# PSUM bank plan of the attention pass: transposed probabilities share the score banks, projections rotate over the freed banks

A Trainium2 kernel in raw Bass, reviewed for correctness before it was run.

## The reference

~~~python
import numpy as np
import jax
import jax.numpy as jnp
def _softmax(x, axis=-1):
    return jax.nn.softmax(x, axis=axis)
def _gelu(x):
    return jax.nn.gelu(x, approximate=True)
def _silu(x):
    return jax.nn.silu(x)
def _sigmoid(x):
    return jax.nn.sigmoid(x)
def _layernorm(x, axis=-1, eps=1e-05):
    m = jnp.mean(x, axis=axis, keepdims=True)
    v = jnp.var(x, axis=axis, keepdims=True)
    return (x - m) / jnp.sqrt(v + eps)
def _scatter_add(tgt, idx, src, axis=0):
    return tgt.at[idx].add(src)
def _segment_sum(src, seg, n):
    return jax.ops.segment_sum(src, seg, n)
kernel_name = 'mk_adj_resnorm_d2_adj_r2_d04b25'
def setup_inputs(seed: int=0):
    np.random.seed(seed)
    _w = jnp.asarray
    def _rec_inputs():
        import jax
        import jax.numpy as jnp
        _gk = jax.random.key(seed)
        x = -0.0001538 + 1 * jax.random.normal(jax.random.fold_in(_gk, 1), (64, 128, 384), jnp.float32)
        _a = jax.random.bernoulli(jax.random.fold_in(_gk, 2), 0.125, (64, 128, 128))
        _a = jnp.logical_or(_a, jnp.swapaxes(_a, -1, -2))
        _a = jnp.logical_or(_a, jnp.eye(128, dtype=bool))
        _af = _a.astype(jnp.float32)
        _af = _af * jax.random.uniform(jax.random.fold_in(_gk, 3), (64, 128, 128), jnp.float32, 0.05, 4.42607)
        adj = _af
        return (x, adj)
    x, adj = _rec_inputs()
    def _L0_gnn_setup():
        import jax, jax.numpy as jnp
        import numpy as np
        NUM_HEADS = 12
        HIDDEN = 384
        HEAD = HIDDEN // NUM_HEADS
        SCALE = HIDDEN ** (-0.5)
        key = jax.random.key(seed)
        ks = jax.random.split(key, 8)
        B, N = (16, 256)
        std = HIDDEN ** (-0.5)
        return {'x': jax.random.normal(ks[0], (B, N, HIDDEN), dtype=jnp.float32), 'encoding_bias': jax.random.normal(ks[1], (B, N, N), dtype=jnp.float32), 'Wq': jax.random.normal(ks[2], (HIDDEN, HIDDEN), dtype=jnp.float32) * std, 'Wk': jax.random.normal(ks[3], (HIDDEN, HIDDEN), dtype=jnp.float32) * std, 'Wv': jax.random.normal(ks[4], (HIDDEN, HIDDEN), dtype=jnp.float32) * std, 'bv': jax.random.normal(ks[5], (HIDDEN,), dtype=jnp.float32) * 0.01, 'Wo': jax.random.normal(ks[6], (HIDDEN, HIDDEN), dtype=jnp.float32) * std, 'bo': jax.random.normal(ks[7], (HIDDEN,), dtype=jnp.float32) * 0.01}
    _L0_gnn_all = _L0_gnn_setup()
    _L0_gnn_in = {k: v for k, v in _L0_gnn_all.items() if k in ('Wq', 'Wk', 'Wv', 'bv', 'Wo', 'bo')}
    del _L0_gnn_all
    def _L1_gnn_setup():
        import jax, jax.numpy as jnp
        import numpy as np
        D_MODEL = 384
        NHEADS = 8
        D_FF = 1536
        B, N = (8, 512)
        EPS = 1e-06
        def _rmsnorm(x, alpha, gamma):
            x = x * jax.lax.rsqrt(jnp.mean(x * x, axis=-1, keepdims=True) + EPS)
            return alpha * x + gamma
        key = jax.random.key(seed)
        ks = jax.random.split(key, 10)
        d, f = (D_MODEL, D_FF)
        s = 1.0 / np.sqrt(d)
        inp = {'x': jax.random.normal(ks[0], (B, N, d), dtype=jnp.float32), 'attn_bias': jax.random.normal(ks[1], (B, N, N), dtype=jnp.float32), 'wq': jax.random.normal(ks[2], (d, d), dtype=jnp.float32) * s, 'bq': jnp.zeros((d,), jnp.float32), 'wk': jax.random.normal(ks[3], (d, d), dtype=jnp.float32) * s, 'bk': jnp.zeros((d,), jnp.float32), 'wv': jax.random.normal(ks[4], (d, d), dtype=jnp.float32) * s, 'bv': jnp.zeros((d,), jnp.float32), 'wo': jax.random.normal(ks[5], (d, d), dtype=jnp.float32) * s, 'bo': jnp.zeros((d,), jnp.float32), 'w1': jax.random.normal(ks[6], (d, f), dtype=jnp.float32) * s, 'b1': jnp.zeros((f,), jnp.float32), 'w2': jax.random.normal(ks[7], (f, d), dtype=jnp.float32) * (1.0 / np.sqrt(f)), 'b2': jnp.zeros((d,), jnp.float32), 'alpha1': jnp.ones((d,), jnp.float32), 'gamma1': jnp.ones((d,), jnp.float32), 'alpha2': jnp.ones((d,), jnp.float32), 'gamma2': jnp.ones((d,), jnp.float32)}
        return inp
    _L1_gnn_all = _L1_gnn_setup()
    _L1_gnn_in = {k: v for k, v in _L1_gnn_all.items() if k in ('wq', 'bq', 'wk', 'bk', 'wv', 'bv', 'wo', 'bo', 'w1', 'b1', 'w2', 'b2', 'alpha1', 'gamma1', 'alpha2', 'gamma2')}
    del _L1_gnn_all
    return {'x': x, 'adj': adj, 'L0_gnn_Wq': _L0_gnn_in['Wq'], 'L0_gnn_Wk': _L0_gnn_in['Wk'], 'L0_gnn_Wv': _L0_gnn_in['Wv'], 'L0_gnn_bv': _L0_gnn_in['bv'], 'L0_gnn_Wo': _L0_gnn_in['Wo'], 'L0_gnn_bo': _L0_gnn_in['bo'], 'L1_gnn_wq': _L1_gnn_in['wq'], 'L1_gnn_bq': _L1_gnn_in['bq'], 'L1_gnn_wk': _L1_gnn_in['wk'], 'L1_gnn_bk': _L1_gnn_in['bk'], 'L1_gnn_wv': _L1_gnn_in['wv'], 'L1_gnn_bv': _L1_gnn_in['bv'], 'L1_gnn_wo': _L1_gnn_in['wo'], 'L1_gnn_bo': _L1_gnn_in['bo'], 'L1_gnn_w1': _L1_gnn_in['w1'], 'L1_gnn_b1': _L1_gnn_in['b1'], 'L1_gnn_w2': _L1_gnn_in['w2'], 'L1_gnn_b2': _L1_gnn_in['b2'], 'L1_gnn_alpha1': _L1_gnn_in['alpha1'], 'L1_gnn_gamma1': _L1_gnn_in['gamma1'], 'L1_gnn_alpha2': _L1_gnn_in['alpha2'], 'L1_gnn_gamma2': _L1_gnn_in['gamma2']}
def reference(x, adj, L0_gnn_Wq, L0_gnn_Wk, L0_gnn_Wv, L0_gnn_bv, L0_gnn_Wo, L0_gnn_bo, L1_gnn_wq, L1_gnn_bq, L1_gnn_wk, L1_gnn_bk, L1_gnn_wv, L1_gnn_bv, L1_gnn_wo, L1_gnn_bo, L1_gnn_w1, L1_gnn_b1, L1_gnn_w2, L1_gnn_b2, L1_gnn_alpha1, L1_gnn_gamma1, L1_gnn_alpha2, L1_gnn_gamma2):
    import jax
    import jax.numpy as jnp
    def _L0_gnn_ref(x, encoding_bias, Wq, Wk, Wv, bv, Wo, bo):
        import jax, jax.numpy as jnp
        import numpy as np
        NUM_HEADS = 12
        HIDDEN = 384
        HEAD = HIDDEN // NUM_HEADS
        SCALE = HIDDEN ** (-0.5)
        B, N, _ = x.shape
        q = (x @ Wq.T).reshape(B, N, NUM_HEADS, HEAD)
        k = (x @ Wk.T).reshape(B, N, NUM_HEADS, HEAD)
        v = (x @ Wv.T + bv).reshape(B, N, NUM_HEADS, HEAD)
        a = jnp.einsum('bnhd,bmhd->bhnm', q, k) * SCALE + encoding_bias[:, None, :, :]
        pad_mask = jnp.all(a == 0, axis=-1)
        a = jnp.where(pad_mask[..., None], -jnp.inf, a)
        a = jax.nn.softmax(a, axis=-1)
        a = jnp.nan_to_num(a)
        o = jnp.einsum('bhnm,bmhd->bnhd', a, v).reshape(B, N, HIDDEN)
        return o @ Wo.T + bo
    def _L1_gnn_ref(x, attn_bias, wq, bq, wk, bk, wv, bv, wo, bo, w1, b1, w2, b2, alpha1, gamma1, alpha2, gamma2):
        import jax, jax.numpy as jnp
        import numpy as np
        D_MODEL = 384
        NHEADS = 8
        D_FF = 1536
        B, N = (8, 512)
        EPS = 1e-06
        def _rmsnorm(x, alpha, gamma):
            x = x * jax.lax.rsqrt(jnp.mean(x * x, axis=-1, keepdims=True) + EPS)
            return alpha * x + gamma
        b, n, d = x.shape
        h = NHEADS
        dh = d // h
        scaling = dh ** (-0.5)
        def split_heads(t):
            return t.reshape(b, n, h, dh).transpose(0, 2, 1, 3)
        q = split_heads(x @ wq + bq)
        k = split_heads(x @ wk + bk)
        v = split_heads(x @ wv + bv)
        scores = jnp.einsum('bhqd,bhkd->bhqk', q, k) * scaling
        scores = scores + attn_bias[:, None, :, :]
        attn = jax.nn.softmax(scores, axis=-1)
        ctx = jnp.einsum('bhij,bhjd->bhid', attn, v)
        ctx = ctx.transpose(0, 2, 1, 3).reshape(b, n, d)
        attn_out = ctx @ wo + bo
        x = _rmsnorm(x + attn_out, alpha1, gamma1)
        ff = jax.nn.silu(x @ w1 + b1) @ w2 + b2
        x = _rmsnorm(x + ff, alpha2, gamma2)
        return x
    x = _layernorm(x + _L0_gnn_ref(x, adj, L0_gnn_Wq, L0_gnn_Wk, L0_gnn_Wv, L0_gnn_bv, L0_gnn_Wo, L0_gnn_bo), axis=-1)
    x = _layernorm(x + _L1_gnn_ref(x, adj, L1_gnn_wq, L1_gnn_bq, L1_gnn_wk, L1_gnn_bk, L1_gnn_wv, L1_gnn_bv, L1_gnn_wo, L1_gnn_bo, L1_gnn_w1, L1_gnn_b1, L1_gnn_w2, L1_gnn_b2, L1_gnn_alpha1, L1_gnn_gamma1, L1_gnn_alpha2, L1_gnn_gamma2), axis=-1)
    return x
_drawn_inputs = setup_inputs
def setup_inputs(seed=0):
    import zlib
    import numpy as np
    out = dict(_drawn_inputs(seed))
    spreads = {'L1_gnn_bq': (0.0, 0.8),
     'L1_gnn_bk': (0.0, 0.8),
     'L1_gnn_bv': (0.0, 0.1),
     'L1_gnn_bo': (0.0, 0.1),
     'L1_gnn_b1': (0.0, 0.329),
     'L1_gnn_b2': (0.0, 0.1),
     'L1_gnn_alpha1': (1.0, 0.2),
     'L1_gnn_gamma1': (1.0, 0.2),
     'L1_gnn_alpha2': (1.0, 0.2),
     'L1_gnn_gamma2': (1.0, 0.2)}
    factors = {'L0_gnn_bv': 5.101, 'L0_gnn_bo': 5.889}
    for name, (base, spread) in spreads.items():
        noise = np.random.default_rng([zlib.crc32(name.encode()), seed]).standard_normal(out[name].shape)
        drawn = base * np.exp(spread * noise) if base else spread * noise
        out[name] = jnp.asarray(drawn.astype(out[name].dtype))
    for name, factor in factors.items():
        out[name] = (out[name] * factor).astype(out[name].dtype)
    return out
~~~

## The kernel before

This version passed the check below.

Parts that the change does not touch are left out, as marked.

~~~python
from contextlib import ExitStack
import concourse.bass as bass
from concourse import mybir
F32 = mybir.dt.float32
F32R = mybir.dt.float32r
ALU = mybir.AluOpType
ACT = mybir.ActivationFunctionType
AX = mybir.AxisListType
P = 128
D = 384
DC = D // P
G = 4
TOK = G * P
HIGH, LOW = 0, 1
PARTS = [(HIGH, HIGH), (HIGH, LOW), (LOW, HIGH)]
LOWEST = -3.4028234663852886e38
LN_EPS = 1e-5
RMS_EPS = 1e-6
def at_least(eng, sem, value):
    if isinstance(value, int) and value <= 0:
        return
    eng.wait_ge(sem, value)
def at_least_apart(eng, sem, value, passed):
    if isinstance(value, int):
        at_least(eng, sem, value)
    else:
# ... lines 27 to 36 left out
def attention_pass(nc, tag, x_in, xT_in, adj_in, wq_in, wk_in, wv_in, wo_in, bq_in, bk_in, bv_in, bo_in,
                   alpha_in, gamma_in, out, heads, masked,
                   x_nat, x_loaded, x_ahead, ahead, stored, stored_before):
    B = x_in.shape[0]
    TILES = B // G
    DH = D // heads
    SCALE = float(D if masked else DH) ** -0.5
    HB = 4
    NB = heads // HB
    DHP = 32 if DH == 32 else 64
    OC = heads * DHP // P
    HPC = P // DHP
    blocks = []
    for c in range(DC):
        for h in range(heads):
            r0, r1 = max(h * DH, c * P), min((h + 1) * DH, (c + 1) * P)
            if r0 < r1:
                blocks.append((c, h, r0 - c * P, r1 - r0))
    NBLK = len(blocks)
# ... lines 56 to 64 left out
    XS = 0 if given else DC
    USE = {"X": 0, "K": XS, "Q": XS + DC, "V": XS + 2 * DC}
    USES = XS + 2 * DC + G
    HIGHS = XS + 2 * DC
    XP = 2 if given else 1
    with ExitStack() as ctx:
        def sb(name, shape, dt=F32):
            return ctx.enter_context(nc.sbuf_tensor(f"{tag}_{name}", shape, dt))
        def sem(name):
            return ctx.enter_context(nc.semaphore(f"{tag}_{name}"))
# ... lines 75 to 96 left out
        probs = sb("probs", [P, 2, heads, P])
        pT = sb("pT", [P, max(heads, OC * 3), P])
        oT = sb("oT", [P, 2, OC, P], F32R)
        y = sb("y", [P, 2, D])
        o_nat = sb("o_nat", [P, 2, D])
        row_max = sb("row_max", [P, 2, heads])
        neg_max = sb("neg_max", [P, 2, heads])
        row_abs = sb("row_abs", [P, 2, heads])
        row_sum = sb("row_sum", [P, 2, heads])
        inv_sum = sb("inv_sum", [P, 2, heads])
        weight = sb("weight", [P, 2, heads])
        stats = sb("stats", [P, 6])
        mean_var = sb("mean_var", [P, 2, 2])
        scalars = sb("scalars", [P, 4])
        minus_half = sb("minus_half", [P, 1])
        bank = ctx.enter_context(nc.psum_tensor(f"{tag}_bank", [P, 8, 512], F32))
        s_bank = bank[:, 0:NB, :]
        t_bank = bank[:, 3:5, :]
        j_bank = bank[:, 5:7, :]
        o_bank = bank[:, 7, :]
        w_loaded = [sem(f"w_loaded{i}") for i in range(4)]
        vectors_loaded = sem("vectors_loaded")
        bias_scaled = sem("bias_scaled")
        blk_zeroed = sem("blk_zeroed")
        zeroed = sem("zeroed")
        const_made = sem("const_made")
        w_high = sem("w_high")
        w_low = sem("w_low")
        xT_staged = [sem(f"xT_staged{i}") for i in range(2)]
        xT_loaded = [sem(f"xT_loaded{i}") for i in range(2)]
        xT_high = sem("xT_high")
        xT_low = sem("xT_low")
        adj_loaded = [sem(f"adj_loaded{i}") for i in range(2)]
        k_blk_loaded = [sem(f"k_blk_loaded{i}") for i in range(2)]
# ... lines 131 to 136 left out
        exp_done = sem("exp_done")
        pT_ready = sem("pT_ready")
        o_high_done = sem("o_high_done")
        j_done = sem("j_done")
        s_read = sem("s_read")
        neg_max_ready = sem("neg_max_ready")
        abs_done = sem("abs_done")
# ... lines 144 to 160 left out
        stage = [probs[:, :, :, :].rearrange("p a h k -> p (a h k)")[:, 0:DC * D].rearrange("p (c d) -> p c d", c=DC),
                 second[:, 0:DC * D].rearrange("p (c d) -> p c d", c=DC),
                 v[:, :, :, :, :].rearrange("p a g h d -> p (a g h d)")[:, 0:DC * D].rearrange("p (c d) -> p c d", c=DC),
                 pT[:, :, :].rearrange("p h k -> p (h k)")[:, 0:OC * D].rearrange("p (c d) -> p c d", c=OC)]
        FIRST = [("X", c) for c in range(XS)] + [(k, c) for k in "KQ" for c in range(DC)] + [("V", g) for g in range(G)]
        if given:
            EARLY = [[], [], [], []]
            BEFORE = [[("K", 0)], [("K", 2)], [("Q", 1), ("Q", 2)], [("V", 1)]]
            AFTER = [[("K", 1)], [("Q", 0)], [("V", 0)], [("V", 2), ("V", 3)]]
            EXPS = [{"start": 10, "pT": 12}] * G
        else:
            EARLY = [[("X", 0), ("X", 1)], [], [], []]
            BEFORE = [[("X", 2)], [("K", 2), ("Q", 0)], [("Q", 2), ("V", 0)], [("V", 2)]]
            AFTER = [[("K", 0), ("K", 1)], [("Q", 1)], [("V", 1)], [("V", 3)]]
            EXPS = [{("X", 1): 4, "pT": 8, ("K", 0): 12}, {"start": 5, ("K", 2): 9, "pT": 12},
                    {"start": 5, ("Q", 2): 8, "pT": 12}, {"start": 4, "pT": 12}]
        is_last = lambda t: isinstance(t, int) and t == TILES - 1
        block = ctx.enter_context(nc.Block())
        weights = [(stage[0], wk_in, w_qkv[1], 1.0), (stage[1], wq_in, w_qkv[0], SCALE),
                   (stage[2], wv_in, w_qkv[2], 1.0), (stage[3], wo_in, w_o, 1.0)]
        W_READY = {"K": 1, "Q": 2, "V": 3, "O": 4}
# ... lines 182 to 186 left out
        def _(sp):
# ... lines 188 to 195 left out
            def load_xT(t, p, c):
                at_least_apart(sp, xT_low, (t + 2) * DC + c - 1, sp_passed)
                if c == 0:
                    at_least_apart(sp, j_ready, (t + 1) * USES, sp_passed)
                sp.dma_start(xT_raw[:, (p * DC + c) % 2, :], xT_v[bass.ds(t + 2, 1), :, c].rearrange("a p n -> p (a n)")).then_inc(xT_loaded[(p * DC + c) % 2], 16)
            def load_adj(t, p):
                sp.dma_start(adj[:, p, :, :], adj_v[bass.ds(t, 1)].rearrange("a p g d -> p (a g) d")).then_inc(adj_loaded[p], 16)
            def load_k_blk(t, p, g):
                n = t * G + g
                at_least_apart(sp, high_done, t * HIGHS + USE["Q"], sp_passed)
                at_least_apart(sp, j_done, t * USES + USE["Q"], sp_passed)
                at_least_apart(sp, s_ready, (n - 1) * NB, sp_passed)
                if DH == 32:
                    for j in range(HB):
# ... lines 210 to 227 left out
            load_w(1)
            for dst, src in columns:
                with nc.allow_non_contiguous_dma(reason="bias columns, 384 elements once"):
                    sp.dma_start(dst[:, :], src.rearrange("(c p) -> p c", p=P)).then_inc(vectors_loaded, 16)
            for dst, src in vectors:
                sp.dma_start(dst[:, :], src.rearrange("(a d) -> a d", a=1).to_broadcast([P, D])).then_inc(vectors_loaded, 16)
            load_w(2)
            load_adj(0, 0)
# ... lines 236 to 258 left out
            def tile(t, pair, p):
                for g in range(G):
                    if not (is_last(t) and g >= 2):
                        load_k_blk(t + (g + 2) // G, (p + (g + 2) // G) % 2, (g + 2) % G)
                    if is_last(t) and g == 2:
                        sp.wait_ge(xb_ready, (TILES - 1) * G)
                        for i in range(2):
                            sp.wait_ge(stored[i], 16 * (TILES - 1) * G // 2)
                        for dst, src, loaded in ahead:
                            sp.dma_start(dst, src).then_inc(loaded, 16)
                    more = not (isinstance(t, int) and t >= TILES - 2)
                    if g < DC and more and given:
                        load_xT(t, p, g)
                    if g == 3 and more:
                        at_least_apart(sp, xb_ready, (t + 1) * G, sp_passed)
                        load_x(t + 2, p)
                    if g == 3 and more:
                        at_least_apart(sp, s_read, (t * G + G) * NB, sp_passed)
                        load_adj(t + 2, p)
                    if g >= 2:
                        store(t, g - 2)
                    elif not (isinstance(t, int) and t == 0):
                        store(t - 1, g + 2)
            walk_tiles(sp, TILES, tile)
            store(TILES - 1, 2)
            store(TILES - 1, 3)
        @block.tensor
        def _(pe):
            def free_j(u):
                at_least(pe, j_done, u - 1)
            def have_xT(t):
                if given:
                    at_least(pe, xT_low, (t + 1) * DC)
                else:
                    at_least(pe, j_done, t * USES + XS)
            def project(t, pair, p, kind, i):
                u = t * USES + USE[kind] + i
                dst = j_bank[:, (p * USES + USE[kind] + i) % 2, :]
                if kind == "X":
                    if i == 0:
                        at_least(pe, x_loaded[p], 16 * (pair + 1))
                    free_j(u)
                    for g in range(G):
                        mm = pe.transpose(dst[:, g * P:(g + 1) * P], x_nat[:, p, g, i * P:(i + 1) * P], ident[:, :])
                elif kind in "QK":
                    have_xT(t)
                    free_j(u)
                    w = w_qkv["QK".index(kind)]
                    todo = [(c, a, b) for c in range(DC) for a, b in PARTS]
                    for k, (c, a, b) in enumerate(todo):
                        mm = pe.matmul(dst, w[:, a, c, i * P:(i + 1) * P], xT[:, p % XP, b, c, :],
                                       start=k == 0, stop=k == len(todo) - 1)
                else:
                    have_xT(t)
                    free_j(u)
                    todo = [(c, a, b) for c in range(DC) for a, b in PARTS]
                    for k, (c, a, b) in enumerate(todo):
                        mm = pe.matmul(dst[:, 0:D], xT[:, p % XP, a, c, i * P:(i + 1) * P], w_qkv[2][:, b, c, :],
                                       start=k == 0, stop=k == len(todo) - 1)
                mm.then_inc(j_ready, 1)
            def score(t, p, g):
                n = t * G + g
                at_least(pe, k_blk_loaded[g % 2], 16 * (HB if DH == 32 else NBLK) * (t * 2 + g // 2 + 1))
                at_least(pe, j_done, t * USES + USE["V"])
                for b in range(NB):
                    mine = [r for r in runs if r[3] // HB == b]
                    at_least(pe, s_read, (n - 1) * NB + b + 1)
                    for k, (c, i, m, h) in enumerate(mine):
                        for a, part in enumerate(PARTS):
                            col = (h % HB) * P
                            mm = pe.matmul(s_bank[:, b, col:col + m * P], qT[:, p, part[0], c, g * P:(g + 1) * P],
                                           k_blk[:, g % 2, part[1], i:i + m, :],
                                           start=k == 0 and a == 0, stop=k == len(mine) - 1 and a == 2,
                                           skip_group_check=len(mine) > 1)
                    mm.then_inc(s_ready, 1)
            def turn(t, g, banks):
                n = t * G + g
                for q in banks:
                    at_least(pe, probs_ready, n * NB + q + 1)
                    at_least(pe, pT_ready, n * NB + q - 1)
                    for j in range(HB):
                        mm = pe.transpose(t_bank[:, (NB * g + q) % 2, j * P:(j + 1) * P],
                                          probs[:, g % 2, q * HB + j, :], ident[:, :])
                    mm.then_inc(t_ready, 1)
            def attend(t, p, g):
                n = t * G + g
                at_least(pe, j_done, t * USES + USE["V"] + g + 1)
                at_least(pe, y_ready, n)
                for h in range(heads):
                    if h % HB == 0:
                        at_least(pe, pT_ready, n * NB + h // HB + 1)
                    r = (h % HPC) * DHP
                    c = h // HPC
                    mm = pe.matmul(o_bank[r:r + DHP, c * P:(c + 1) * P], v[:, p, g, h, :], pT[:, h, :],
                                   start=True, stop=True)
                mm.then_inc(pv_ready, 1)
            def output(t, g):
                n = t * G + g
                if isinstance(t, int) and t == 0 and g == 0:
                    pe.wait_ge(w_low, W_READY["O"])
                at_least(pe, o_low_done, n + 1)
                todo = [(c, a, b) for c in range(OC) for a, b in PARTS]
                for k, (c, a, b) in enumerate(todo):
                    mm = pe.matmul(o_bank[:, 0:D], oT[:, a, c, :], w_o[:, b, c, :],
                                   start=k == 0, stop=k == len(todo) - 1)
                mm.then_inc(op_ready, 1)
            pe.wait_ge(const_made, 2)
            for kind, i in FIRST:
# ... lines 367 to 371 left out
            def tile(t, pair, p):
                for g in range(G):
                    last = is_last(t)
                    if g < G - 1:
                        score(t, p, g + 1)
                    elif not last:
                        score(t + 1, 1 - p, 0)
                    if not last:
                        for kind, i in EARLY[g]:
                            project(t + 1, pair + p, 1 - p, kind, i)
                    if g > 0:
                        output(t, g - 1)
                    elif not (isinstance(t, int) and t == 0):
                        output(t - 1, G - 1)
                    if not last:
                        for kind, i in BEFORE[g]:
                            project(t + 1, pair + p, 1 - p, kind, i)
                    turn(t, g, range(0, 2))
                    if not last:
                        for kind, i in AFTER[g]:
                            project(t + 1, pair + p, 1 - p, kind, i)
                    turn(t, g, range(2, NB))
                    attend(t, p, g)
            walk_tiles(pe, TILES, tile)
            output(TILES - 1, G - 1)
        @block.scalar
        def _(act):
            def high_w(i):
                st, _, dst, scale = weights[i]
                act.wait_ge(w_loaded[i], 16 * (n_wo if i == 3 else 1))
                act.activation(dst[:, HIGH, :, :], st, ACT.Copy, scale=scale).then_inc(w_high, 1)
            def high(t, p, kind, i):
                at_least(act, j_ready, t * USES + USE[kind] + i + 1)
                src = j_bank[:, (p * USES + USE[kind] + i) % 2, :]
                if kind == "X":
                    op = act.activation(xT[:, 0, HIGH, i, :], src, ACT.Copy)
                else:
                    dst = (qT if kind == "Q" else kT)[:, p, HIGH, i, :]
                    if biased:
                        op = act.activation(dst, src, ACT.Identity, bias=(bqs_c if kind == "Q" else bk_c)[:, i:i + 1])
                    else:
                        op = act.activation(dst, src, ACT.Copy)
                op.then_inc(high_done, 1)
            def exp(t, g, h):
                n = t * G + g
                if h % HB == 0:
                    at_least(act, neg_max_ready, n * NB + h // HB + 1)
                if h == 0:
                    at_least(act, t_ready, (n - 1) * NB)
                op = act.activation(probs[:, g % 2, h, :], scores[:, h, :], ACT.Exp,
                                    bias=neg_max[:, g % 2, h:h + 1], accum_out=row_sum[:, g % 2, h:h + 1])
                if h % HB == HB - 1:
                    op.then_inc(exp_done, 1)
            def copy_pT(t, g, q):
                n = t * G + g
                at_least(act, t_ready, n * NB + q + 1)
                act.activation(pT[:, q * HB:(q + 1) * HB, :].rearrange("p h k -> p (h k)"),
                               t_bank[:, (NB * g + q) % 2, :], ACT.Copy).then_inc(pT_ready, 1)
            def high_o(t, g):
                at_least(act, pv_ready, t * G + g + 1)
                act.activation(oT[:, HIGH, :, :].rearrange("p c k -> p (c k)"), o_bank[:, 0:OC * P],
                               ACT.Copy).then_inc(o_high_done, 1)
            def high_xT(pair, p, c):
                k = p * DC + c
                at_least(act, xT_loaded[k % 2], 16 * (pair * DC + k // 2 + 1))
                act.activation(xT[:, p, HIGH, c, :], xT_raw[:, k % 2, :], ACT.Copy).then_inc(xT_high, 1)
            def high_staged(i, c):
                act.wait_ge(xT_staged[i], 16)
                act.activation(xT[:, i, HIGH, c, :], x_nat[:, i, :, :].rearrange("p g d -> p (g d)")[:, c * TOK:(c + 1) * TOK],
                               ACT.Copy).then_inc(xT_high, 1)
            if given:
                high_w(0)
            for c in range(DC):
# ... lines 445 to 451 left out
            if biased:
                act.wait_ge(vectors_loaded, 16 * n_vectors)
                act.activation(bqs_c[:, :], bq_c[:, :], ACT.Copy, scale=SCALE).then_inc(bias_scaled, 1)
                act.wait_ge(bias_scaled, 1)
            for kind, i in FIRST:
# ... lines 457 to 466 left out
            def tile(t, pair, p):
                for g in range(G):
                    last = is_last(t)
                    nt, ng = (t, g + 1) if g < G - 1 else (t + 1, 0)
                    done = 0
                    def exps(mark):
                        nonlocal done
                        if not (last and g == G - 1):
                            upto = heads * EXPS[g].get(mark, 0) // 12
                            for h in range(done, upto):
                                exp(nt, ng, h)
                            done = max(done, upto)
                    def highs(uses):
                        for kind, i in uses:
                            if kind != "V" and not last:
                                high(t + 1, 1 - p, kind, i)
                            exps((kind, i))
                    if given and g > 0 and not (isinstance(t, int) and t >= TILES - 2):
                        high_xT(pair, p, g - 1)
                    exps("start")
                    highs(EARLY[g] + BEFORE[g])
                    for q in range(0, 2):
                        copy_pT(t, g, q)
                    exps("pT")
                    for q in range(2, NB):
                        copy_pT(t, g, q)
                    exps("pT end")
                    highs(AFTER[g])
                    high_o(t, g)
            walk_tiles(act, TILES, tile)
        @block.vector
        def _(dve):
            dve.memset(minus_half[:, :], -0.5).then_inc(zeroed, 1)
            if DHP != DH:
                dve.memset(stage[3], 0.0).then_inc(zeroed, 1)
            def low_w(i):
                st, _, dst, scale = weights[i]
                dve.wait_ge(w_high, i + 1)
                dve.scalar_tensor_tensor(out=dst[:, LOW, :, :], in0=st, scalar=scale,
                                         in1=dst[:, HIGH, :, :].bitcast(F32), op0=ALU.mult,
                                         op1=ALU.subtract).then_inc(w_low, 1)
            def evacuate(t, p, kind, i):
                u = t * USES + USE[kind] + i
                src = j_bank[:, (p * USES + USE[kind] + i) % 2, :]
                if kind == "V":
                    at_least(dve, j_ready, u + 1)
                    op = dve.tensor_tensor(v[:, p, i, :, 0:DH], src[:, 0:D].rearrange("p (h d) -> p h d", h=heads),
                                           bv_b[:, :].rearrange("p (h d) -> p h d", h=heads), ALU.add)
                else:
                    at_least(dve, high_done, t * HIGHS + USE[kind] + i + 1)
                    if kind == "X":
                        dst, hi = xT[:, 0, LOW, i, :], xT[:, 0, HIGH, i, :]
                    else:
                        k = qT if kind == "Q" else kT
                        dst, hi = k[:, p, LOW, i, :], k[:, p, HIGH, i, :]
                    if biased and kind != "X":
                        op = dve.scalar_tensor_tensor(out=dst, in0=src, scalar=(bqs_c if kind == "Q" else bk_c)[:, i:i + 1],
                                                      in1=hi.bitcast(F32), op0=ALU.add, op1=ALU.subtract)
                    else:
                        op = dve.tensor_tensor(dst, src, hi.bitcast(F32), ALU.subtract)
                op.then_inc(j_done, 1)
            def add_adjacency(t, pair, p, g):
                n = t * G + g
                if g == 0:
                    at_least(dve, adj_loaded[p], 16 * (pair + 1))
                at_least(dve, exp_done, n * NB)
                if masked:
                    at_least(dve, abs_done, n)
                for h in range(heads):
                    if h % HB == 0:
                        at_least_apart(dve, s_ready, n * NB + h // HB + 1, dve_passed)
                    op = dve.tensor_tensor_reduce(out=scores[:, h, :], in0=s_bank[:, h // HB, (h % HB) * P:(h % HB + 1) * P],
                                                  in1=adj[:, p, g, :], scale=1.0, scalar=LOWEST, op0=ALU.add,
                                                  op1=ALU.max, accum_out=row_max[:, g % 2, h:h + 1])
                    if h % HB == HB - 1:
                        op.then_inc(s_read, 1)
                    if h % HB == HB - 1:
                        q = h // HB
                        at_least(dve, s_read, n * NB + q + 1)
                        dve.tensor_scalar(neg_max[:, g % 2, q * HB:(q + 1) * HB], row_max[:, g % 2, q * HB:(q + 1) * HB],
                                          -1.0, None, ALU.mult).then_inc(neg_max_ready, 1)
            def largest(t, g):
                dve.tensor_reduce(row_abs[:, g % 2, :], scores[:, :, :], AX.X, ALU.max,
                                  apply_absolute_value=True).then_inc(abs_done, 1)
            def weigh(t, g):
                n = t * G + g
                at_least(dve, exp_done, (n + 1) * NB)
                dst = inv_sum if masked else weight
                dve.reciprocal(dst[:, g % 2, :], row_sum[:, g % 2, :]).then_inc(inv_ready if masked else weight_ready, 1)
                if masked:
                    at_least(dve, inv_ready, n + 1)
# ... lines 558 to 609 left out
            def tile(t, pair, p):
                for g in range(G):
                    last = is_last(t)
                    final = last and g == G - 1
                    nt, npair, np_, ng = (t, pair, p, g + 1) if g < G - 1 else (t + 1, pair + p, 1 - p, 0)
                    if not final:
                        add_adjacency(nt, npair, np_, ng)
                    if not last:
                        for kind, i in EARLY[g]:
                            evacuate(t + 1, 1 - p, kind, i)
                    if g > 0:
                        residual(t, p, g - 1)
                        moments(t, g - 1)
                    elif not (isinstance(t, int) and t == 0):
                        residual(t - 1, 1 - p, G - 1)
                    if not last:
                        for kind, i in BEFORE[g]:
                            evacuate(t + 1, 1 - p, kind, i)
                    if g == 0 and not (isinstance(t, int) and t == 0):
                        moments(t - 1, G - 1)
                    if masked and not final:
                        largest(nt, ng)
                    if not final and given:
                        weigh(nt, ng)
                    if not last:
                        for kind, i in AFTER[g]:
                            evacuate(t + 1, 1 - p, kind, i)
# ... lines 637 to 643 left out
        def _(pool):
# ... lines 645 to 652 left out
            STEPS = 5 if rms else 3
# ... lines 654 to 659 left out
            def normalise(t, g):
                n = t * G + g
                at_least(pool, weight_ready, n + 1)
                for q in range(NB):
                    hs = slice(q * HB, (q + 1) * HB)
                    pool.tensor_tensor(probs[:, g % 2, hs, :], probs[:, g % 2, hs, :],
# ... lines 666 to 701 left out
            def tile(t, pair, p):
                for g in range(G):
                    if g > 0:
                        finish(t, g - 1)
                    elif not (isinstance(t, int) and t == 0):
                        finish(t - 1, G - 1)
                    if g < G - 1:
                        normalise(t, g + 1)
                        add_bo(t, pair, p, g + 1)
                    elif not is_last(t):
                        normalise(t + 1, 0)
                        add_bo(t + 1, pair + p, 1 - p, 0)
                    if given and g > 0 and not (isinstance(t, int) and t >= TILES - 2):
                        low_xT(t, p, g - 1)
            walk_tiles(pool, TILES, tile)
            finish(TILES - 1, G - 1)
def feed_forward_pass(nc, x_in, h_in, w1_in, b1_in, w2_in, b2_in, alpha_in, gamma_in, out,
                      x_nat, h_nat, h_loaded, first_piece, first_loaded, stored_before):
    TILES = x_in.shape[0] // G
    FF = w1_in.shape[1]
    FC = FF // P
    LAG = 2
    TURN = 6
    RING = 3
    with ExitStack() as ctx:
        def sb(name, shape, dt=F32):
            return ctx.enter_context(nc.sbuf_tensor(f"ff_{name}", shape, dt))
        def sem(name):
            return ctx.enter_context(nc.semaphore(f"ff_{name}"))
# ... lines 731 to 749 left out
        bank = ctx.enter_context(nc.psum_tensor("ff_bank", [P, 8, 512], F32))
        f_bank = bank[:, 0:2, :]
        x_bank = bank[:, 2:4, :]
        y_bank = bank[:, 4:8, :]
        b1_loaded = sem("b1_loaded")
        vectors_loaded = sem("vectors_loaded")
# ... lines 756 to 785 left out
        block = ctx.enter_context(nc.Block())
        is_last = lambda t: isinstance(t, int) and t == TILES - 1
        PC = D // P
        PIECES = 2 * FC // PC
# ... lines 790 to 796 left out
        for i in range(PIECES):
            k = (i // 2) * PC
            if i % 2 == 0:
                part, src = w1[:, :, :, k * P:(k + PC) * P], w1_v[:, :, k * P:(k + PC) * P]
            else:
                part, src = w2[:, :, k:k + PC, :], w2_v[:, k:k + PC, :]
            pieces.append((stages[i % len(stages)], part, src))
        w_loaded = [first_loaded] + [sem(f"w_loaded{i}") for i in range(1, PIECES)]
        SPLIT = [-1, -1] + [PC * (i // 2 - 1) + i % 2 for i in range(2, PIECES)]
        vectors = [(b2_b, b2_in), (gamma_b, gamma_in), (alpha_b, alpha_in)]
        @block.sync
        def _(sp):
            def load_piece(i):
                if i >= len(stages):
                    sp.wait_ge(w_low, i - len(stages) + 1)
                st, _, src = pieces[i]
                sp.dma_start(st, src).then_inc(w_loaded[i], 16)
            def load_x(t):
                sp.dma_start(x_nat[:, :, :], x_v[bass.ds(t, 1)].rearrange("a p g d -> p (a g) d")).then_inc(x_loaded, 16)
            with nc.allow_non_contiguous_dma(reason="bias column, 1536 elements once"):
                sp.dma_start(b1_c[:, :], b1_in.rearrange("(c p) -> p c", p=P)).then_inc(b1_loaded, 16)
            for i in range(1, 4):
                load_piece(i)
            for dst, src in vectors:
                sp.dma_start(dst[:, :], src.rearrange("(a d) -> a d", a=1).to_broadcast([P, D])).then_inc(vectors_loaded, 16)
            for done in stored_before:
                sp.wait_ge(done, 16 * TILES * G // 2)
# ... lines 824 to 829 left out
            def tile(t, pair, p):
                if not is_last(t):
                    at_least_apart(sp, hT_psum, (t + 1) * DC, sp_passed)
                    at_least_apart(sp, sums_ready, 2 * (t + 1), sp_passed)
                    load(t + 1)
                if not (isinstance(t, int) and t == 0):
                    at_least_apart(sp, fin_ready, t * G, sp_passed)
                    sp.dma_start(out_v[bass.ds(t - 1, 1)].rearrange("a p g d -> p (a g) d"), o_nat[:, :, :]).then_inc(stored, 16)
# ... lines 838 to 842 left out
        def _(pe):
            def turn(t, p, c):
                if c == 0:
                    at_least(pe, h_loaded, 16 * (t + 1))
                at_least(pe, hT_low, t * DC + c - 1)
                for g in range(G):
                    mm = pe.transpose(x_bank[:, (p + c) % 2, g * P:(g + 1) * P], h_nat[:, g, c * P:(c + 1) * P], ident[:, :])
                mm.then_inc(hT_psum, 1)
            def first(t, p, m):
                if m == 0:
                    at_least(pe, hT_low, (t + 1) * DC)
                if isinstance(t, int) and t == 0 and m % PC == 0:
                    pe.wait_ge(w_low, 2 * (m // PC) + 1)
                at_least(pe, silu_done, t * FC + m - 1)
                todo = [(c, a, b) for c in range(DC) for a, b in PARTS]
                for k, (c, a, b) in enumerate(todo):
                    mm = pe.matmul(f_bank[:, m % 2, :], w1[:, a, c, m * P:(m + 1) * P], hT[:, p, b, c, :],
                                   start=k == 0, stop=k == len(todo) - 1)
                mm.then_inc(f_ready, 1)
            def second(t, m):
                at_least(pe, g_low, t * FC + m + 1)
                if isinstance(t, int) and t == 0 and m % PC == 0:
                    pe.wait_ge(w_low, 2 * (m // PC) + 2)
                for g in range(G):
                    if m == 0:
                        at_least(pe, y_ready, (t - 1) * G + g + 1)
                    for k, (a, b) in enumerate(PARTS):
                        mm = pe.matmul(y_bank[:, g, 0:D], gT[:, m % RING, a, g * P:(g + 1) * P], w2[:, b, m, :],
                                       start=m == 0 and k == 0, stop=m == FC - 1 and k == 2)
                    if m == FC - 1 and g < G - 1:
                        mm.then_inc(y_psum, 1)
                if m == FC - 1:
                    mm.then_inc(y_psum, 1)
                else:
                    mm.then_inc(f2_done, 1)
            pe.wait_ge(const_made, 2)
            for c in range(DC):
# ... lines 880 to 893 left out
        def _(act):
            def high_pieces(step):
                for i, (st, dst, _) in enumerate(pieces):
                    if SPLIT[i] == step:
                        act.wait_ge(w_loaded[i], 16)
                        act.activation(dst[:, HIGH], st, ACT.Copy).then_inc(w_high, 1)
            def high_hT(t, p, c):
                at_least(act, hT_psum, t * DC + c + 1)
                act.activation(hT[:, p, HIGH, c, :], x_bank[:, (p + c) % 2, :], ACT.Copy).then_inc(hT_high, 1)
            for c in range(DC):
                high_hT(0, 0, c)
            high_pieces(-1)
            act.wait_ge(b1_loaded, 16)
            def tile(t, pair, p):
                for m in range(FC):
# ... lines 909 to 913 left out
                    at_least(act, silu_done, n + 1)
                    act.activation(gT[:, m % RING, HIGH, :], act_out[:, m % 2, :], ACT.Copy).then_inc(g_high, 1)
                    if isinstance(t, int) and t == 0:
                        high_pieces(m)
# ... lines 918 to 921 left out
        def _(dve):
            dve.memset(minus_half[:, :], -0.5).then_inc(const_made, 1)
            def low_pieces(step):
                for i, (st, dst, _) in enumerate(pieces):
                    if SPLIT[i] == step:
                        dve.wait_ge(w_high, i + 1)
                        dve.tensor_tensor(dst[:, LOW], st, dst[:, HIGH].bitcast(F32), ALU.subtract).then_inc(w_low, 1)
            def low_hT(t, p, c):
                at_least(dve, hT_high, t * DC + c + 1)
# ... lines 931 to 934 left out
            low_pieces(-1)
            def moments(src, which, g, ready, count, stats_done, done):
                at_least(dve, ready, count)
                dve.bn_stats(stats[:, which, g, :], src[:, g, :]).then_inc(stats_done, 1)
                at_least_apart(dve, stats_done, count, dve_passed)
                dve.bn_aggr(mean_var[:, which, g, :], stats[:, which, g, :]).then_inc(done, 1)
# ... lines 941 to 978 left out
        def _(pool):
# ... lines 980 to 985 left out
            STEPS = 5
# ... lines 987 to 1034 left out
def build(nc, x, xT, adj, q0, k0, v0, bv0, o0, bo0, q1, bq1, k1, bk1, v1, bv1, o1, bo1,
          w1, b1, w2, b2, alpha1, gamma1, alpha2, gamma2, out):
    x1 = nc.dram_tensor("x1", x.shape, F32, kind="Internal").ap()
    h1 = nc.dram_tensor("h1", x.shape, F32, kind="Internal").ap()
    with ExitStack() as ctx:
        def sb(name, shape):
            return ctx.enter_context(nc.sbuf_tensor(name, shape, F32))
        def sem(name):
            return ctx.enter_context(nc.semaphore(name))
# ... lines 1044 to 1060 left out
_INS = ['x', 'x_turned', 'adj', 'L0_gnn_Wq', 'L0_gnn_Wk', 'L0_gnn_Wv', 'L0_gnn_bv', 'L0_gnn_Wo', 'L0_gnn_bo',
# ... lines 1062 to 1064 left out
_TURNED = ['L0_gnn_Wq', 'L0_gnn_Wk', 'L0_gnn_Wv', 'L0_gnn_Wo']
def kernel(**inputs):
# ... lines 1067 to 1072 left out
    for name in _INS:
# ... lines 1074 to 1076 left out
        args.append(nc.dram_tensor(f"in_{name}_dram", a.shape, _mybir.dt.from_np(a.dtype), kind="ExternalInput").ap())
    args.append(nc.dram_tensor("out_dram", (64, 128, 384), _mybir.dt.float32, kind="ExternalOutput").ap())
# ... lines 1079 to 1082 left out
~~~

## The change

The change gives up the two dedicated transpose banks. The transposes of the probabilities go into the score bank whose contents have already been consumed, so the projections rotate over `JB = 7 - NB` banks (four or five) instead of two. The waits are rewritten for the new reuse order: `free_j` follows the last use of the same bank, `score` waits for the pT copies, and `turn` waits for the score reads. PE and ACT then transpose and copy all `NB` banks of a graph in one run.

~~~diff
--- before.py
+++ after.py
@@ -110,10 +110,10 @@
         scalars = sb("scalars", [P, 4])
         minus_half = sb("minus_half", [P, 1])
         bank = ctx.enter_context(nc.psum_tensor(f"{tag}_bank", [P, 8, 512], F32))
         s_bank = bank[:, 0:NB, :]
-        t_bank = bank[:, 3:5, :]
-        j_bank = bank[:, 5:7, :]
+        JB = 7 - NB
+        j_bank = bank[:, NB:7, :]
         o_bank = bank[:, 7, :]
         w_loaded = [sem(f"w_loaded{i}") for i in range(4)]
         vectors_loaded = sem("vectors_loaded")
         bias_scaled = sem("bias_scaled")
@@ -283,35 +283,36 @@
             store(TILES - 1, 2)
             store(TILES - 1, 3)
         @block.tensor
         def _(pe):
-            def free_j(u):
-                at_least(pe, j_done, u - 1)
+            def free_j(t, k):
+                last = k - JB if k >= JB else max(j for j in range(USES) if j % JB == k % JB) - USES
+                at_least(pe, j_done, t * USES + last + 1)
             def have_xT(t):
                 if given:
                     at_least(pe, xT_low, (t + 1) * DC)
                 else:
                     at_least(pe, j_done, t * USES + XS)
             def project(t, pair, p, kind, i):
-                u = t * USES + USE[kind] + i
-                dst = j_bank[:, (p * USES + USE[kind] + i) % 2, :]
+                k_use = USE[kind] + i
+                dst = j_bank[:, (USE[kind] + i) % JB, :]
                 if kind == "X":
                     if i == 0:
                         at_least(pe, x_loaded[p], 16 * (pair + 1))
-                    free_j(u)
+                    free_j(t, k_use)
                     for g in range(G):
                         mm = pe.transpose(dst[:, g * P:(g + 1) * P], x_nat[:, p, g, i * P:(i + 1) * P], ident[:, :])
                 elif kind in "QK":
                     have_xT(t)
-                    free_j(u)
+                    free_j(t, k_use)
                     w = w_qkv["QK".index(kind)]
                     todo = [(c, a, b) for c in range(DC) for a, b in PARTS]
                     for k, (c, a, b) in enumerate(todo):
                         mm = pe.matmul(dst, w[:, a, c, i * P:(i + 1) * P], xT[:, p % XP, b, c, :],
                                        start=k == 0, stop=k == len(todo) - 1)
                 else:
                     have_xT(t)
-                    free_j(u)
+                    free_j(t, k_use)
                     todo = [(c, a, b) for c in range(DC) for a, b in PARTS]
                     for k, (c, a, b) in enumerate(todo):
                         mm = pe.matmul(dst[:, 0:D], xT[:, p % XP, a, c, i * P:(i + 1) * P], w_qkv[2][:, b, c, :],
                                        start=k == 0, stop=k == len(todo) - 1)
@@ -321,24 +322,24 @@
                 at_least(pe, k_blk_loaded[g % 2], 16 * (HB if DH == 32 else NBLK) * (t * 2 + g // 2 + 1))
                 at_least(pe, j_done, t * USES + USE["V"])
                 for b in range(NB):
                     mine = [r for r in runs if r[3] // HB == b]
-                    at_least(pe, s_read, (n - 1) * NB + b + 1)
+                    at_least(pe, pT_ready, (n - 2) * NB + b + 1)
                     for k, (c, i, m, h) in enumerate(mine):
                         for a, part in enumerate(PARTS):
                             col = (h % HB) * P
                             mm = pe.matmul(s_bank[:, b, col:col + m * P], qT[:, p, part[0], c, g * P:(g + 1) * P],
                                            k_blk[:, g % 2, part[1], i:i + m, :],
                                            start=k == 0 and a == 0, stop=k == len(mine) - 1 and a == 2,
                                            skip_group_check=len(mine) > 1)
                     mm.then_inc(s_ready, 1)
-            def turn(t, g, banks):
-                n = t * G + g
-                for q in banks:
+            def turn(t, g):
+                n = t * G + g
+                for q in range(NB):
                     at_least(pe, probs_ready, n * NB + q + 1)
-                    at_least(pe, pT_ready, n * NB + q - 1)
+                    at_least(pe, s_read, (min(n + 2, B) if isinstance(n, int) else n + 2) * NB)
                     for j in range(HB):
-                        mm = pe.transpose(t_bank[:, (NB * g + q) % 2, j * P:(j + 1) * P],
+                        mm = pe.transpose(s_bank[:, q, j * P:(j + 1) * P],
                                           probs[:, g % 2, q * HB + j, :], ident[:, :])
                     mm.then_inc(t_ready, 1)
             def attend(t, p, g):
                 n = t * G + g
@@ -385,13 +386,12 @@
                         output(t - 1, G - 1)
                     if not last:
                         for kind, i in BEFORE[g]:
                             project(t + 1, pair + p, 1 - p, kind, i)
-                    turn(t, g, range(0, 2))
+                    turn(t, g)
                     if not last:
                         for kind, i in AFTER[g]:
                             project(t + 1, pair + p, 1 - p, kind, i)
-                    turn(t, g, range(2, NB))
                     attend(t, p, g)
             walk_tiles(pe, TILES, tile)
             output(TILES - 1, G - 1)
         @block.scalar
@@ -401,9 +401,9 @@
                 act.wait_ge(w_loaded[i], 16 * (n_wo if i == 3 else 1))
                 act.activation(dst[:, HIGH, :, :], st, ACT.Copy, scale=scale).then_inc(w_high, 1)
             def high(t, p, kind, i):
                 at_least(act, j_ready, t * USES + USE[kind] + i + 1)
-                src = j_bank[:, (p * USES + USE[kind] + i) % 2, :]
+                src = j_bank[:, (USE[kind] + i) % JB, :]
                 if kind == "X":
                     op = act.activation(xT[:, 0, HIGH, i, :], src, ACT.Copy)
                 else:
                     dst = (qT if kind == "Q" else kT)[:, p, HIGH, i, :]
@@ -425,9 +425,9 @@
             def copy_pT(t, g, q):
                 n = t * G + g
                 at_least(act, t_ready, n * NB + q + 1)
                 act.activation(pT[:, q * HB:(q + 1) * HB, :].rearrange("p h k -> p (h k)"),
-                               t_bank[:, (NB * g + q) % 2, :], ACT.Copy).then_inc(pT_ready, 1)
+                               s_bank[:, q, :], ACT.Copy).then_inc(pT_ready, 1)
             def high_o(t, g):
                 at_least(act, pv_ready, t * G + g + 1)
                 act.activation(oT[:, HIGH, :, :].rearrange("p c k -> p (c k)"), o_bank[:, 0:OC * P],
                                ACT.Copy).then_inc(o_high_done, 1)
@@ -484,14 +484,11 @@
                     if given and g > 0 and not (isinstance(t, int) and t >= TILES - 2):
                         high_xT(pair, p, g - 1)
                     exps("start")
                     highs(EARLY[g] + BEFORE[g])
-                    for q in range(0, 2):
+                    for q in range(NB):
                         copy_pT(t, g, q)
                     exps("pT")
-                    for q in range(2, NB):
-                        copy_pT(t, g, q)
-                    exps("pT end")
                     highs(AFTER[g])
                     high_o(t, g)
             walk_tiles(act, TILES, tile)
         @block.vector
@@ -506,9 +503,9 @@
                                          in1=dst[:, HIGH, :, :].bitcast(F32), op0=ALU.mult,
                                          op1=ALU.subtract).then_inc(w_low, 1)
             def evacuate(t, p, kind, i):
                 u = t * USES + USE[kind] + i
-                src = j_bank[:, (p * USES + USE[kind] + i) % 2, :]
+                src = j_bank[:, (USE[kind] + i) % JB, :]
                 if kind == "V":
                     at_least(dve, j_ready, u + 1)
                     op = dve.tensor_tensor(v[:, p, i, :, 0:DH], src[:, 0:D].rearrange("p (h d) -> p h d", h=heads),
                                            bv_b[:, :].rearrange("p (h d) -> p h d", h=heads), ALU.add)
~~~

## The check

The check is the build for the chip, then a run in the instruction-level simulator with its race detector on. The run must end, and the outputs must be finite and agree with the reference within bounds. The ways it can end:

A. it passes
B. a data race: two accesses to the same memory (SBUF, PSUM or DRAM) that nothing orders, a PSUM bank conflict among them
C. a semaphore race: a wait that different increments can meet, or an increment or clear that is not ordered with a wait and can change what the wait sees
D. deadlock or hang: instructions wait on each other for ever, whether the build finds the cycle, the simulator stops, or the run times out
E. NaN or inf turns up in an output or on the way
F. wrong values: finite, but they differ from the reference by more than the check allows
G. a read of memory that was never written or still holds another tile's data, or an access out of bounds
H. the build refuses the kernel: no space, an operand or instruction that the hardware rules do not allow, or a check of the builder such as low-precision accumulation
I. the chip stops the program with an error

## The review, before the run

Sizes: B = 64 and TILES = 16. Pass 0 has 12 heads, so NB = 3, JB = 4, USES = 10. Pass 1 has 8 heads, so NB = 2, JB = 5, USES = 13. In both passes the score, projection and output banks are disjoint and fill all eight.

**Projection banks.** PE, ACT and DVE all index with `(USE[kind] + i) % JB`, restarting each tile.
- For `k < JB`, `free_j` picks the last use of that bank in the previous tile. Pass 0 gives last = -2, -1, -4, -3 for k = 0..3. Pass 1 gives -3, -2, -1, -5, -4 for k = 0..4.
- `evacuate` runs in use order, so a `j_done` count names a use. DVE evacuates after `high_done`, so ACT's read of the bank is covered too.
- No threshold exceeds the old `u - 1`, so there is no new stall here.
- The old reuse wait was also not what protected `xT`, `qT` or `v`. Those rest on PE order and `j_ready`.

**Score banks, steady state.** PE order is score(0), score(1), turn(0), attend(0), score(2), turn(1), and so on.
- turn(n) overwrites score(n+1). It waits for `s_read` at (n+2)*NB, which covers DVE's reads of every bank.
- score(n) for n >= 2 overwrites turn(n-2). It waits for `pT_ready` at (n-2)*NB+b+1, which is the matching ACT copy.
- turn(63) follows turn(62) with no score between them. attend(62) has already waited for all of pT(62), and `min(n + 2, B)` caps the `s_read` count at 64*NB. This end is safe.

**Score banks, start.** At n = 1 the bank's previous user is score(0), not a transpose.
- The old wait was `s_read >= (n - 1) * NB + b + 1`, which is b+1. The new value is `(n - 2) * NB + b + 1`: -2, -1, 0 in pass 0 and -1, 0 in pass 1.
- `at_least` returns without a wait for an int value <= 0, and the first graph has int n. So score(1) starts writing bank b with no wait on `add_adjacency(0)`, which reads `s_bank[:, h // HB, ...]` on DVE.

Other waits that might order the two:
- `k_blk_loaded[1]`: the load of n = 1 waits for `s_ready` at 0, which is nothing, and for K's `high_done` and `j_done`.
- `j_done >= USE["V"]` covers only the K and Q evacuations (in pass 1 also those of X), which precede score(0).
- The V projections now wait at most for `j_done` 6 (pass 0) or 8 (pass 1), so they no longer hold PE back either.
- The turn(0) wait on `s_read` comes after score(1) in PE order.
- An accidental order would need the unshown DVE prologue to make V's low weights after `add_adjacency(0)`, with PE projecting V between the two scores.

Without that accident, PE writes a PSUM bank that DVE may still be reading. The Trainium skill's page on PSUM calls a matmul write meeting a VectorE read of one bank and quadrant a collision, with wrong data for the reader. Program order on PE does not help, because the reader is another engine. Both passes have the hole.

**Deadlock.** turn(n) now needs all of `add_adjacency(n+1)`. DVE does that first in the iteration. It needs exp(n), finished in ACT's previous iteration, and score(n+1), earlier on PE. ACT's early exps need `neg_max_ready(n+1)` and the transposes of graph n-1, which ACT's copies of pT(n-1) have already waited for. Moving the AFTER projections behind all transposes matches ACT's order. No cycle found.

**Exp schedule.** No `EXPS` table holds the removed mark `"pT end"`. Every g still reaches 12/12, through `"pT"` or `("K", 0)`.

**Accumulation bits.** Transposes leave bits set in a score bank. The first score matmul of each bank has `start` and clears them, so later heads in that bank overwrite first and then accumulate correctly.

**pT and probs.** turn(n) follows attend(n-1) on PE, so `copy_pT` cannot overwrite pT still being read. The probs reuse wait on `t_ready` is unchanged.

**Dtypes and shapes.** Transposes remain fp32 into fp32 banks, 4 × 128 columns. No new operand form appears.

Least trusted place: `at_least(pe, pT_ready, (n - 2) * NB + b + 1)` in `score`, at n = 1.

Chances: A 0.11, B 0.77, C 0.02, D 0.03, E 0.01, F 0.03, G 0.01, H 0.01, I 0.01.

Forecast: B.

## The result

The version failed with a data race.

~~~text
PsumBankConflict: PSUM bank conflict (core 0): PE WRITE(a0_bank) and the earlier DVE READ(a0_bank) both use PSUM bank 0, partitions 0-31, and nothing orders them: the earlier instruction is DVE instruction #21 and engine PE is only synchronized with DVE instructions through #13. Two engines may not access one 2048-byte PSUM bank within the same 32-partition quadrant at the same time, reads included and whether or not their bytes overlap (here partitions 0-127 on DVE and 0-127 on PE): the bank is one single-ported RAM per partition and the hardware does not arbitrate. On trn2 the NEFF runs to completion and NRT reports TRAINIUM_NC_ERROR_TYPE_PSUM_COLLISION (NRT_EXEC_COMPLETED_WITH_ERR, code 1004), a colliding read can return corrupted data and a colliding Activation or DVE write is mostly dropped; measured for every pairing of a PE write, an Activation read or write and a DVE read or write in one block, clean across quadrants and across banks. Order the two with a semaphore wait, or put them on different banks. (neuron-cc's scheduler fences such pairs, in a pass concourse does not run; Tile serializes the accesses to each PSUM bank.)
Prior Instruction I-3756 : DVE TENSOR_TENSOR_REDUCE_ADD_MAX out=[dt.float32@a0_scores_set+384:[[1536, 128], [1, 128]], dt.float32@a0_row_max_set+3:[[24, 128], [1, 1]]] in=[dt.float32@a0_bank_set+384:[[4096, 128], [1, 128]], dt.float32@a0_adj_set:[[1024, 128], [1, 128]], -340282346638528860000000000000000000000, 1] isa_opcode=174 verify=True op_name=TENSOR_TENSOR_REDUCE_ADD_MAX rd1_en=True subdim=0 shape=CustomDveShape.TTSS imm2=0.0 row=1 perf_max=0 stateful=False 
Current Instruction I-676 :  PE Matmult wait:S[a0_j_done]>=6 out=[dt.float32@a0_bank_set:[[4096, 128], [1, 512]]] in=[dt.float32r@a0_k_blk_set+3072:[[6144, 128], [1, 512]], dt.float32r@a0_qT_set+128:[[6144, 128], [1, 128]]] start_tensor_calc=True stop_tensor_calc=False tile_size=(128, 128) tile_position=(0, 0) 
~~~

## The repair

A later version passed the same check. Against the failing version:

~~~diff
--- before.py
+++ after.py
@@ -317,18 +317,20 @@
                         mm = pe.matmul(dst[:, 0:D], xT[:, p % XP, a, c, i * P:(i + 1) * P], w_qkv[2][:, b, c, :],
                                        start=k == 0, stop=k == len(todo) - 1)
                 mm.then_inc(j_ready, 1)
             def score(t, p, g):
                 n = t * G + g
                 at_least(pe, k_blk_loaded[g % 2], 16 * (HB if DH == 32 else NBLK) * (t * 2 + g // 2 + 1))
                 at_least(pe, j_done, t * USES + USE["V"])
                 for b in range(NB):
                     mine = [r for r in runs if r[3] // HB == b]
+                    if isinstance(n, int) and n == 1:
+                        pe.wait_ge(s_read, b + 1)
                     at_least(pe, pT_ready, (n - 2) * NB + b + 1)
                     for k, (c, i, m, h) in enumerate(mine):
                         for a, part in enumerate(PARTS):
                             col = (h % HB) * P
                             mm = pe.matmul(s_bank[:, b, col:col + m * P], qT[:, p, part[0], c, g * P:(g + 1) * P],
                                            k_blk[:, g % 2, part[1], i:i + m, :],
                                            start=k == 0 and a == 0, stop=k == len(mine) - 1 and a == 2,
                                            skip_group_check=len(mine) > 1)
                     mm.then_inc(s_ready, 1)
~~~

## Why

The fault is one replaced wait in `score`. Before the change, the matmuls for graph n waited with `at_least(pe, s_read, (n - 1) * NB + b + 1)`: DVE had to have read bank b for graph n-1. The change moved the transposes of graph n-2 into the same score banks and replaced that wait with `at_least(pe, pT_ready, (n - 2) * NB + b + 1)`. From n = 2 on this is right. Bank b was last used by `turn` for graph n-2, which itself waited for the score reads, and its last reader is the ACT copy that `pT_ready` counts.

At n = 1 there is no graph -1. The previous user of bank b is the score matmul of graph 0, and its reader is `add_adjacency` on DVE. The new threshold there is `-NB + b + 1`, which in pass 0 (NB = 3) is -2, -1, 0. `at_least` returns without emitting a wait for an integer that is `<= 0`, so nothing is left that orders PE after these DVE reads.

The message identifies the pair.
- **PE side.** The instruction reads `a0_qT_set+128`, the query columns of g = 1. It also reads `a0_k_blk_set+3072`, half of a 6144-element row, so `g % 2` is 1. Its output is bank 0, 512 columns. This is the first matmul of graph 1 in bank 0. The wait printed on it is `S[a0_j_done]>=6`, which is `USE["V"]` with `XS = 0`.
- **DVE side.** The instruction reads `a0_bank_set+384` and writes `a0_row_max_set+3`. That is head 3 in half 0, with `a0_adj_set` at offset 0, so it is graph 0. It is the last reader of bank 0, and the one that carries `s_read`.

The tool says PE is ordered with DVE only through #13, while the reader is #21.

The wait in `turn` on these DVE reads, `at_least(pe, s_read, (min(n + 2, B) if isinstance(n, int) else n + 2) * NB)`, comes after `score(t, p, g + 1)` in PE's order. For graph 0 it comes too late to hold back graph 1's score matmuls.

The repair adds `pe.wait_ge(s_read, b + 1)` under `if isinstance(n, int) and n == 1:`. Increment number b + 1 of `s_read` rides on the last DVE instruction that reads bank b in graph 0, so the matmul starts after that reader has completed. This restores the old threshold for the one trip that the new formula does not cover. It is a cure, not a silencing: the wait orders the very pair reported. The rest of the bank plan is unchanged and passed. That includes `free_j`, the `JB` rotation, the single `turn`, and the copies from `s_bank`, so none of these needed mending to pass the check.

The run stopped in pass 0. Pass 1 has the same hole by arithmetic (NB = 2 gives -1 and 0), and the repair covers it. No run shows pass 1 failing by itself.

## On a chip

Yes, it could do harm: nothing holds the PE write back while DVE reads the same bank. The Trainium skill's page on PSUM says the hardware does not arbitrate such a meeting: the run ends with status 1004 and the reader mostly gets wrong data. By the code, a PE write that merely arrived first would also replace graph 0's scores before they are read; whether the two overlap on a real chip was not run.

## The review in hindsight

The forecast was right, and it named the line and the trip. The deciding step was to split the score banks into steady state, end and start, and to ask who used the bank before n = 1. The review put real numbers into `(n - 2) * NB + b + 1` ("-2, -1, 0 in pass 0 and -1, 0 in pass 1") and recalled that `at_least` drops such waits. It then went through the other PE waits one by one. The message bears out its reading of `j_done >= USE["V"]`, since the failing matmul carries just that wait at 6.

It left a small chance that the prologue, which is left out, ordered the two by accident. The run shows that in pass 0 it did not. The places it closed as safe (projection rotation, end cap, deadlock) are unchanged in the version that passed.

## What to carry to other kernels

When a buffer gets a new user between two old ones, the wait for the old reader may be replaced by a wait for the new reader, n-2 in place of n-1 for example. Work out the first trips by hand, because there the new user has not yet run and the old reader is still the one to wait for. A helper that skips thresholds of zero or less turns such a trip into no wait at all. For PSUM, ask this per bank and per pair of engines, reads included, since the Trainium skill says two engines may not meet in one bank and quadrant.
